# A change to a kernel

A Trainium2 kernel in raw Bass. Each change is traced through the code before it is run; then its result is given, and at the end why.

## The inputs

From the reference program:

~~~python
kernel_name = 'mk_xattn_ffn_d2_seqx_r8_51dac0'
~~~

The reference program's inputs, by name, type and shape:

~~~text
x: float32 [128, 64, 128]
ctx_1024: float32 [128, 64, 128]
L0_xattn_Wq: float32 [128, 128]
L0_xattn_bq: float32 [128]
L0_xattn_Wk: float32 [128, 128]
L0_xattn_bk: float32 [128]
L0_xattn_Wv: float32 [128, 128]
L0_xattn_bv: float32 [128]
L0_xattn_Wo: float32 [128, 128]
L0_xattn_bo: float32 [128]
L0_xattn_Wg: float32 [128, 1]
L0_xattn_ln_q_g: float32 [128]
L0_xattn_ln_q_b: float32 [128]
L0_xattn_ln_kv_g: float32 [128]
L0_xattn_ln_kv_b: float32 [128]
L0_xattn_ln_o_g: float32 [128]
L0_xattn_ln_o_b: float32 [128]
L0_ffn_w1_w: float32 [512, 128]
L0_ffn_w1_s: float32 [512]
L0_ffn_w2_w: float32 [512, 128]
L0_ffn_w2_s: float32 [512]
L0_ffn_h1_w: float32 [512, 512]
L0_ffn_h1_s: float32 [512]
L0_ffn_h2_w: float32 [512, 512]
L0_ffn_h2_s: float32 [512]
L0_ffn_w3_w: float32 [128, 512]
L0_ffn_w3_s: float32 [128]
L1_xattn_w_q: float32 [128, 128]
L1_xattn_b_q: float32 [128]
L1_xattn_w_k: float32 [128, 128]
L1_xattn_b_k: float32 [128]
L1_xattn_w_v: float32 [128, 128]
L1_xattn_b_v: float32 [128]
L1_xattn_w_o: float32 [128, 128]
L1_xattn_b_o: float32 [128]
L1_ffn_W1: float32 [128, 512]
L1_ffn_b1: float32 [512]
L1_ffn_W2: float32 [512, 128]
L1_ffn_b2: float32 [128]
~~~

## The kernel

This version passes the check below. Parts that the changes do not touch are left out, as marked.

~~~python
from contextlib import ExitStack
import concourse.bass as bass
from concourse import mybir
ALU = mybir.AluOpType
ACT = mybir.ActivationFunctionType
AX = mybir.AxisListType
F32 = mybir.dt.float32
F32R = mybir.dt.float32r
I32 = mybir.dt.int32
P = 128
EPS = 1e-5
HEADS = 16
# ... lines 13 to 16 left out
PAIR_COLS = 32
UNROLL = 4
def wait(eng, sem, count):
    if isinstance(count, int) and count <= 0:
        return
    eng.wait_ge(sem, count)
def span(i, width):
    return slice(i * width, (i + 1) * width) if isinstance(i, int) else bass.ds(i * width, width)
class Steps:
    def __init__(self, total, lead, lag, unroll):
        self.total, self.first, self.last, self.unroll = total, -lead, total + lag, unroll
        self.lo = -(-lag // unroll) * unroll
        self.hi = (total - lead) // unroll * unroll
    def run(self, eng, step):
        for j in range(self.first, self.lo):
            step(j, j % self.unroll)
        with eng.Fori(self.lo, self.hi, self.unroll) as base:
            for u in range(self.unroll):
                step(base + u, u)
        for j in range(self.hi, self.last):
            step(j, j % self.unroll)
    def on(self, i):
        return not isinstance(i, int) or 0 <= i < self.total
def column(a):
    return a.rearrange("(p a) -> p a", a=1)
def row_everywhere(a):
    return a.rearrange("(a n) -> a n", a=1).to_broadcast([P, P])
def prepare(nc, t, a):
    with ExitStack() as ctx:
        def sb(name, shape, dt=F32):
# ... lines 47 to 56 stand in the diff
        sums = sb("sums", [P, 4])
        vb = sb("vb", [P, 2])
        lo_top = sb("lo_top", [P, 1])
        vb_wide = sb("vb_wide", [P, 2, P])
# ... lines 61 to 67 stand in the diff
        v_zero = sem("v_zero")
        turned = sem("turned")
        hi_taken, lo_taken = sem("hi_taken"), sem("lo_taken")
        l1_taken = sem("l1_taken")
        lo_top_ready, lo_row_ready = sem("lo_top_ready"), sem("lo_row_ready")
# ... lines 73 to 100 stand in the diff
                         "L0_xattn_ln_kv_g", "L0_xattn_ln_kv_b", "L1_xattn_b_q", "L1_xattn_b_k", "L1_xattn_b_v"]
                for n, k in enumerate(names):
                    act.dma_start(cols[:, n:n + 1], column(a[k])).then_inc(ld_small, 16)
# ... lines 104 to 120 stand in the diff
                act.wait_ge(turned, 12)
                for n in (0, 1, 3):
                    act.activation(t.wa[:, 1, n, :], ps[:, 3, n * P:(n + 1) * P], ACT.Copy)
# ... lines 124 to 146 stand in the diff
                nc.gpsimd.affine_select(out=t.head_mask[:, :], in_=t.head_mask[:, :], compare_op=ALU.is_ge, fill=0.0,
                                        base=0, pattern=[[-HEAD_DIM, HEADS]], channel_multiplier=1).then_inc(consts_ready, 1)
# ... lines 149 to 171 stand in the diff
                    last = nc.tensor.transpose(ps[:, 3, r * P:(r + 1) * P], raw_l1[:, r, :], t.ident[:, :])
                last.then_inc(turned, 1)
                pe.wait_ge(lo_top_ready, 1)
                nc.tensor.transpose(ps_b[0:1, P:2 * P], lo_top[:, 0:1], t.ident[:, :]).then_inc(lo_row_ready, 1)
                pe.wait_ge(vb_ready, 1)
                nc.tensor.matmul(ps_r[:, 0, 0:P], vb_wide[:, 0, :], raw_l0[:, 3, :], start=True, stop=True)
                pe.wait_ge(l1_taken, 1)
                nc.tensor.matmul(ps_r[:, 1, 0:P], vb_wide[:, 1, :], t.wa[:, 1, 3, :], start=True, stop=True).then_inc(bias_row_ps, 1)
# ... lines 180 to 191 stand in the diff
                nc.vector.tensor_scalar(t.wa[:, 0, 2, :].rearrange(by_half[0], q=2, d=HEAD_DIM),
                                        raw_l0[:, 2, :].rearrange(by_half[1], q=2, d=HEAD_DIM), cols[:, 5:6], None, ALU.mult)
                nc.vector.tensor_copy(t.wa[:, 0, 3, :], raw_l0[:, 3, :])
                nc.vector.tensor_tensor(t.gate_w[:, :], cols[:, 10:11], cols[:, 3:4], ALU.mult)
                nc.vector.tensor_tensor_reduce(out=vb_wide[:, 0, :], in0=rows[:, 0, :], in1=rows[:, 1, :], scale=1.0, scalar=0.0,
                                               op0=ALU.mult, op1=ALU.add, accum_out=sums[:, 0:1]).then_inc(chain, 1)
                dve.wait_ge(chain, 1)
                nc.vector.tensor_scalar(t.gate_nb[:, :], sums[:, 0:1], -1.0, None, ALU.mult)
                dve.wait_ge(bias_ps, 1)
                nc.vector.tensor_tensor(sums[:, 1:2], ps_b[:, 0:1], cols[:, 0:1], ALU.add)
                nc.vector.tensor_tensor(t.qk_bias[:, 0, 1:2], ps_b[:, 1:2], cols[:, 1:2], ALU.add)
                nc.vector.tensor_tensor(vb[:, 0:1], ps_b[:, 2:3], cols[:, 2:3], ALU.add)
                nc.vector.tensor_copy(vb[:, 1:2], cols[:, 9:10])
                nc.vector.tensor_scalar(t.qk_bias[:, 1, 0:1], cols[:, 7:8], s, None, ALU.mult)
                nc.vector.tensor_copy(t.qk_bias[:, 1, 1:2], cols[:, 8:9]).then_inc(chain, 1)
                dve.wait_ge(chain, 2)
                nc.vector.tensor_scalar(t.qk_bias[:, 0, 0:1], sums[:, 1:2], s, None, ALU.mult)
                nc.vector.tensor_copy(vb_wide[:, :, :], vb[:, :].unsqueeze(2).to_broadcast([P, 2, P])).then_inc(vb_ready, 1)
                for g in range(11):
                    dve.wait_ge(hi_taken, g + 1)
# ... lines 212 to 218 stand in the diff
                nc.vector.tensor_reduce(out=lo_top[:, 0:1], in_=t.w_lo[:, :, :].rearrange("p g n -> p (g n)").bitcast(F32),
# ... lines 220 to 225 stand in the diff
                nc.vector.tensor_scalar(t.wa[:, 1, 0, :], t.wa[:, 1, 0, :], s, None, ALU.mult)
def attention(nc, t, layer):
    gated = layer == 0
    T = t.tiles
    steps = Steps(T, lead=5, lag=9, unroll=UNROLL)
    on = steps.on
    wq, wk, wv, wo = (t.wa[:, layer, n, :] for n in range(4))
    with ExitStack() as ctx:
        def sb(name, shape, dt=F32):
            return ctx.enter_context(nc.sbuf_tensor(f"{name}{layer}", shape, dt))
        def psum(name, n=1):
            return ctx.enter_context(nc.psum_tensor(f"{name}{layer}", [P, 512 * n], F32))
        def sem(name):
            return ctx.enter_context(nc.semaphore(f"{name}{layer}"))
        stats = sb("stats", [P, UNROLL, 2, 6])
        moments = sb("moments", [P, UNROLL, 2, 2])
        spread = sb("spread", [P, UNROLL, 3])
        rstd = sb("rstd", [P, UNROLL, 3])
        offset = sb("offset", [P, UNROLL, 2])
        normed = sb("normed", [P, UNROLL, 2, P])
        turned = sb("turned", [P, 2, 2, P])
        q_t = sb("q_t", [P, UNROLL, P])
        k_t = sb("k_t", [P, UNROLL, P])
        k_heads = sb("k_heads", [P, 2, HEADS, P])
        top = sb("top", [P, 2, HEADS])
        prob = sb("prob", [P, 2, HEADS * SEQ])
        prob_t = sb("prob_t", [P, 2, PAIRS, P])
        sums_t = sb("sums_t", [P, 2, 2, P])
        rden = sb("rden", [P, 2, PAIRS, 2])
        heads_out = sb("heads_out", [P, 2, P])
        out_t = sb("out_t", [P, 2, P])
        if gated:
# ... lines 258 to 302 left out
        closing_row = t.ln_o_b[:, :] if gated else t.bias_row[:, 1, :]
        NORMS = 2 if gated else 1
        def upto(count):
            return min(count, T) if isinstance(count, int) else count
        def rstd_step(j):
            return j + 6
        with nc.Block() as block:
            @block.tensor
            def _(pe):
                def step(j, u):
# ... lines 313 to 330 left out
                    if on(i):
# ... lines 332 to 334 left out
                        for half in range(2):
                            last = nc.tensor.transpose(ps_in[:, (2 + half) * P:(3 + half) * P], sums_t[:, s % 2, half, :], t.ident[:, :])
                        last.then_inc(sums_back, 1)
                    i, s = j + 3, (u + 3) % UNROLL
                    if on(i):
# ... lines 340 to 342 left out
                        for n in range(2):
                            last = nc.tensor.transpose(ps_in[:, n * P:(n + 1) * P], normed[:, s, n, :], t.ident[:, :])
                        last.then_inc(in_t_done, 1)
                    i, s = j - 4, u
                    if on(i):
# ... lines 348 to 350 left out
                        nc.tensor.transpose(ps_o[:, 2 * P:3 * P], heads_out[:, s % 2, :], t.ident[:, :]).then_inc(heads_t_done, 1)
                    i, s = j - 2, (u - 2) % UNROLL
                    if on(i):
                        wait(pe, prob_t_taken, i + 1)
                        wait(pe, sums_taken, i)
                        for b in range(PER_TILE):
                            for half in range(2):
                                for c in range(4):
                                    hp = 4 * half + c
                                    last = nc.tensor.matmul(
                                        ps_o[PAIR_COLS * c:PAIR_COLS * (c + 1), half * P + b * SEQ:half * P + (b + 1) * SEQ],
                                        t.v_by_pair[:, s, b * PAIRS + hp, :],
# ... lines 363 to 365 left out
                    if on(i):
                        wait(pe, exp_done, i + 1)
                        wait(pe, prob_t_taken, i)
                        for hp in range(PAIRS):
                            last = nc.tensor.transpose(ps_pt[:, hp * P:(hp + 1) * P],
                                                       prob[:, s % 2, hp * P:(hp + 1) * P], t.ident[:, :])
                        last.then_inc(prob_t_done, 1)
                    i, s = j + 2, (u + 2) % UNROLL
                    if on(i):
# ... lines 375 to 378 left out
                        for b in range(PER_TILE):
                            for h2 in range(2):
                                last = nc.tensor.matmul(
                                    ps_qkv[h2 * SEQ:(h2 + 1) * SEQ, 2 * P + b * SEQ:2 * P + (b + 1) * SEQ],
                                    turned[:, s % 2, 1, b * SEQ:(b + 1) * SEQ],
                                    wv[:, h2 * SEQ:(h2 + 1) * SEQ], start=True, stop=True)
                        if gated:
# ... lines 386 to 389 left out
            def _(act):
                def step(j, u):
                    i, s = j + 3, (u + 3) % UNROLL
                    if on(i):
                        wait(act, in_t_done, i + 1)
                        wait(act, qkv_done, i - 1)
                        nc.scalar.activation(turned[:, s % 2, :, :], ps_in[:, 0:2 * P].rearrange("p (n d) -> p n d", n=2),
                                             ACT.Copy).then_inc(in_t_taken, 1)
                    i, s = j - 4, u
                    if on(i):
# ... lines 400 to 402 left out
                        nc.scalar.activation(out_t[:, s % 2, :], ps_o[:, 2 * P:3 * P], ACT.Copy).then_inc(out_t_ready, 1)
                    i, s = j - 2, (u - 2) % UNROLL
                    if on(i):
                        wait(act, pv_done, i + 1)
                        wait(act, sums_back, i - 1)
                        nc.scalar.activation(sums_t[:, s % 2, :, :], ps_o[:, 0:2 * P].rearrange("p (n d) -> p n d", n=2),
                                             ACT.Copy).then_inc(sums_taken, 1)
                    i, s = j - 1, (u - 1) % UNROLL
                    if on(i):
                        wait(act, prob_t_done, i + 1)
                        wait(act, pv_done, i - 1)
                        nc.scalar.activation(prob_t[:, s % 2, :, :], ps_pt[:, :].rearrange("p (n d) -> p n d", n=PAIRS),
                                             ACT.Copy).then_inc(prob_t_taken, 1)
                    i, s = j + 2, (u + 2) % UNROLL
                    if on(i):
# ... lines 418 to 425 left out
                        for h2 in range(2):
                            rows = slice(h2 * SEQ, (h2 + 1) * SEQ)
                            last = nc.scalar.activation(
                                t.v_by_pair[rows, s, :, h2 * HEAD_DIM:(h2 + 1) * HEAD_DIM],
                                ps_qkv[rows, 2 * P:3 * P].rearrange("p (m d) -> p m d", d=HEAD_DIM), ACT.Copy)
                        if gated:
# ... lines 432 to 435 left out
                    if on(i):
                        wait(act, offset_ready, i + 1)
                        wait(act, in_t_done, i - 3)
                        src = (t.x[:, span(i, P)], t.ctx[:, span(i, P)])
# ... lines 440 to 442 left out
                        if not gated:
                            last = nc.scalar.activation(normed[:, s, 1, :], src[1], ACT.Copy)
# ... lines 445 to 450 left out
            def _(pool):
                def step(j, u):
# ... lines 453 to 461 left out
                    first, last = NORMS, 0
                    if on(i):
                        wait(pool, spread_ready, i + 1)
                        wait(pool, norm_ready, i - 3)
                        first, last = 0, NORMS
                    if gated and on(j - 7):
# ... lines 468 to 470 left out
                    if last:
                        nc.gpsimd.tensor_tensor(rstd[:, s, first:last], spread[:, s, first:last], t.minus_half[:, first:last],
# ... lines 473 to 478 left out
            def _(dve):
                def step(j, u):
# ... lines 481 to 486 left out
                    if gated and on(b):
                        wait(dve, y_done, b + 1)
                        wait(dve, x_done, b - 3)
                        nc.vector.tensor_tensor(y[:, sb_, :], ps_y[:, 0:P], t.bias_row[:, 0, :], ALU.add).then_inc(y_taken, 1)
                    if not gated and on(b):
                        wait(dve, y_done, b + 1)
                        wait(dve, biased, b + 1)
                        nc.vector.tensor_tensor(t.x[:, span(b, P)], ps_y[:, 0:P], t.x[:, span(b, P)], ALU.add).then_inc(y_taken, 1)
                    if on(c):
                        wait(dve, sums_back, c + 1)
                        wait(dve, in_t_taken, upto(j + 3))
                        nc.vector.reciprocal(rden[:, sc % 2, :, :], sums[:, :, 2 * HEAD_DIM:2 * HEAD_DIM + 2]).then_inc(rden_ready, 1)
                    if gated and on(b):
                        nc.vector.tensor_scalar(gate[:, sb_:sb_ + 1], gate_exp[:, span(b, 1)], 1.0, None, ALU.add).then_inc(y_chain, 1)
                        wait(dve, y_taken, b + 1)
                        nc.vector.bn_stats(y_stats[:, :], y[:, sb_, :]).then_inc(y_chain, 1)
                    if on(c):
                        wait(dve, rden_ready, c + 1)
                        wait(dve, heads_t_done, c - 1)
                        nc.vector.tensor_tensor(heads_out[:, sc % 2, :].rearrange("p (m h d) -> p m h d", h=2, d=HEAD_DIM),
                                                sums[:, :, 0:2 * HEAD_DIM].rearrange("p m (h d) -> p m h d", d=HEAD_DIM),
                                                rden[:, sc % 2, :, :].unsqueeze(3).to_broadcast([P, PAIRS, 2, HEAD_DIM]),
                                                ALU.mult).then_inc(heads_ready, 1)
                    if gated and on(b):
                        wait(dve, y_chain, 5 * b + 2)
                        nc.vector.reciprocal(gate[:, sb_:sb_ + 1], gate[:, sb_:sb_ + 1]).then_inc(y_chain, 1)
                        nc.vector.bn_aggr(y_moments[:, sb_, :], y_stats[:, :]).then_inc(y_chain, 1)
                    if gated and on(a):
                        wait(dve, rstd_ready, rstd_step(j - 1))
                        wait(dve, x_done, a)
                        nc.vector.tensor_tensor(y_scale[:, 0:1], rstd[:, sa, 2:3], gate[:, sa:sa + 1], ALU.mult)
                        nc.vector.scalar_tensor_tensor(out=y_gain[:, :], in0=y[:, sa, :], scalar=y_moments[:, sa, 0:1],
                                                       in1=t.ln_o_g[:, :], op0=ALU.subtract, op1=ALU.mult).then_inc(y2_chain, 1)
                    if gated and on(b):
# ... lines 521 to 526 stand in the diff
                            last = nc.vector.bn_stats(stats[:, sf, n, :], src[n])
                        last.then_inc(ln_chain, 1)
                    if gated and on(a):
                        wait(dve, y2_chain, a + 1)
                        wait(dve, biased, a + 1)
                        nc.vector.scalar_tensor_tensor(out=t.x[:, span(a, P)], in0=y_gain[:, :], scalar=y_scale[:, 0:1],
                                                       in1=t.x[:, span(a, P)], op0=ALU.mult, op1=ALU.add).then_inc(x_done, 1)
                    if gated and on(b):
                        wait(dve, y_chain, 5 * b + 5)
                        wait(dve, rstd_ready, rstd_step(j - 3))
                        nc.vector.tensor_scalar(spread[:, sb_, 2:3], y_tmp[:, sb_:sb_ + 1], EPS, None,
                                                ALU.add).then_inc(y_spread_ready, 1)
                    if on(k):
                        if on(f):
                            wait(dve, ln_chain, 2 * f + 1)
                            wait(dve, offset_ready, f - 3)
                        wait(dve, scores_done, k + 1)
                        nc.vector.tensor_reduce(out=top[:, u % 2, :], in_=ps_s[:, :].rearrange("p (h k) -> p h k", h=HEADS),
                                                op=ALU.max, axis=AX.X).then_inc(top_ready, 1)
                    if on(f):
                        if not on(k):
                            wait(dve, ln_chain, 2 * f + 1)
                            wait(dve, offset_ready, f - 3)
                        for n in range(NORMS):
                            last = nc.vector.bn_aggr(moments[:, sf, n, :], stats[:, sf, n, :])
                        last.then_inc(ln_chain, 1)
                    if on(j + 4):
                        wait(dve, rstd_ready, rstd_step(j - 1))
                        wait(dve, norm_ready, j + 1)
                        nc.vector.scalar_tensor_tensor(out=offset[:, u, 0:NORMS], in0=moments[:, u, 0:NORMS, 0], scalar=-1.0,
                                                       in1=rstd[:, u, 0:NORMS], op0=ALU.mult, op1=ALU.mult).then_inc(offset_ready, 1)
                    if on(f):
                        wait(dve, ln_chain, 2 * f + 2)
                        wait(dve, rstd_ready, rstd_step(j - 4))
                        if gated:
# ... lines 562 to 573 left out
def split_products(nc, out, w_hi, w_lo, x_hi, x_lo, first, last):
    if w_lo is not None:
        nc.tensor.matmul(out, w_lo, x_hi, start=first, stop=False)
    nc.tensor.matmul(out, w_hi, x_lo, start=first and w_lo is None, stop=False)
# ... lines 578 to 580 left out
def gated_feed_forward(nc, t):
    N = t.tiles // CHUNK_TILES
    steps = Steps(N, lead=2, lag=2, unroll=1)
    on = steps.on
    LEVELS = 3
    with ExitStack() as ctx:
        def sb(name, shape, dt=F32):
            return ctx.enter_context(nc.sbuf_tensor(f"g_{name}", shape, dt))
        def psum(name, n=1):
            return ctx.enter_context(nc.psum_tensor(f"g_{name}", [P, 512 * n], F32))
        def sem(name):
            return ctx.enter_context(nc.semaphore(f"g_{name}"))
# ... lines 593 to 603 left out
        ps = psum("ps", 6)
# ... lines 605 to 622 left out
        def bank(n):
            return ps[:, n * 512:(n + 1) * 512]
        def pair(o):
            return (4, 0, 2, 4)[o]
        with nc.Block() as block:
            @block.tensor
            def _(pe):
                def program(with_lo):
                    def w(g, cols):
                        return t.w_hi[:, g, cols], t.w_lo[:, g, cols] if with_lo else None
                    def turn_in(i):
                        if on(i):
                            wait(pe, norm_ready, i + 1)
                            wait(pe, x_lo_ready, i)
                            for k in range(CHUNK_TILES):
                                last = nc.tensor.transpose(ps_in[:, k * P:(k + 1) * P], normed[:, k, :], t.ident[:, :])
# ... lines 639 to 650 left out
                    def middle(i, level):
# ... lines 652 to 654 left out
                        for o in range(4):
                            if level == 1:
                                wait(pe, act_ready[2], 4 * (i - 1) + o + 1)
                            elif isinstance(i, int) and i + 1 >= N:
# ... lines 659 to 674 left out
                    def turn_back(i):
                        if on(i):
                            wait(pe, out_taken, i + 1)
                            for k in range(CHUNK_TILES):
                                last = nc.tensor.transpose(ps_out[:, k * P:(k + 1) * P], out_t[:, k * P:(k + 1) * P], t.ident[:, :])
# ... lines 680 to 695 left out
            def _(act):
                def hidden(i, level):
                    if not on(i):
                        return
                    for o in range(4):
                        wait(act, done[level], 4 * i + o + 1)
                        wait(act, lo_ready[level], 4 * i + o - 1)
                        if o < 2:
                            if level == 1:
                                wait(act, lo_ready[2], 4 * i)
                            elif isinstance(i, int) and i + 1 >= N:
# ... lines 707 to 712 left out
                def split_hi(i, level, o):
                    wait(act, act_ready[level], 4 * i + o + 1)
                    wait(act, *readers(i, level))
                    nc.scalar.activation(h_hi[level][:, o, :], h[:, o % 2, :], ACT.Copy).then_inc(hi_ready[level], 1)
                def readers(i, level):
                    if level == LEVELS - 1:
                        return out_done, i
                    return done[level + 1], 4 * i
                def take_in(i):
                    if on(i):
                        wait(act, in_t_done, i + 1)
                        wait(act, done[0], 4 * i)
                        nc.scalar.activation(x_hi[:, :], ps_in[:, :], ACT.Copy).then_inc(x_hi_ready, 1)
                def take_out(i):
                    if on(i):
                        wait(act, out_done, i + 1)
                        wait(act, back_done, i)
                        nc.scalar.activation(out_t[:, :], ps_out[:, :], ACT.Copy, scale=t.s3[:, 0:1]).then_inc(out_taken, 1)
                def silu_stage(i, after):
                    if not on(i):
                        take_out(after)
                        return
                    for o in range(4):
                        wait(act, done[0], 4 * i + o + 1)
                        wait(act, act_ready[0], 4 * i + o - 1)
                        nc.scalar.activation(silu[:, o % 2, :], bank(pair(o)), ACT.Silu,
                                             scale=t.s[:, 0, o:o + 1]).then_inc(silu_ready, 1)
                        if o > 0:
                            split_hi(i, 0, o - 1)
                        if o == 1:
                            take_out(after)
                    split_hi(i, 0, 3)
                def step(j, u):
                    take_in(j + 1)
# ... lines 747 to 752 stand in the diff
                def step(j, u):
                    if on(j + 2):
                        wait(pool, spread_ready, j + 3)
                        wait(pool, norm_ready, j + 2)
                        nc.gpsimd.tensor_tensor(rstd[:, :], spread[:, :], t.minus_half[:, 0:CHUNK_TILES], ALU.pow).then_inc(rstd_ready, 1)
                steps.run(pool, step)
            @block.vector
            def _(dve):
                def split_lo(i, level, o):
                    wait(dve, hi_ready[level], 4 * i + o + 1)
                    nc.vector.tensor_tensor(h_lo[level][:, o, :], h[:, o % 2, :], h_hi[level][:, o, :].bitcast(F32),
                                            ALU.subtract).then_inc(lo_ready[level], 1)
                def measure(i):
                    for k in range(CHUNK_TILES):
                        last = nc.vector.bn_stats(stats[:, k, :], t.x[:, span(i * CHUNK_TILES + k, P)])
                    last.then_inc(stats_chain, 1)
                    wait(dve, stats_chain, 2 * i + 1)
                def moments_of(i):
                    for k in range(CHUNK_TILES):
                        last = nc.vector.bn_aggr(moments[:, k, :], stats[:, k, :])
                    last.then_inc(stats_chain, 1)
                    wait(dve, stats_chain, 2 * i + 2)
                    wait(dve, rstd_ready, i)
                    nc.vector.tensor_scalar(spread[:, :], moments[:, :, 1], EPS, None, ALU.add).then_inc(spread_ready, 1)
                def normalise(i):
                    if not on(i):
                        return
                    wait(dve, rstd_ready, i + 1)
                    wait(dve, in_t_done, i)
                    for k in range(CHUNK_TILES):
# ... lines 783 to 789 left out
                        nc.vector.tensor_tensor(x_lo[:, :], ps_in[:, :], x_hi[:, :].bitcast(F32), ALU.subtract).then_inc(x_lo_ready, 1)
                def product_stage(i):
                    if not on(i):
                        return
                    for o in range(4):
                        wait(dve, silu_ready, 4 * i + o + 1)
                        wait(dve, *((lo_ready[0], 4 * i + o - 1) if o > 1 else (lo_ready[1], 4 * i)))
                        nc.vector.scalar_tensor_tensor(out=h[:, o % 2, :], in0=bank(pair(o) + 1), scalar=t.s[:, 1, o:o + 1],
                                                       in1=silu[:, o % 2, :], op0=ALU.mult, op1=ALU.mult).then_inc(act_ready[0], 1)
                        if o > 0:
                            split_lo(i, 0, o - 1)
                    split_lo(i, 0, 3)
                def residual(i):
                    if on(i):
                        wait(dve, back_done, i + 1)
                        nc.vector.tensor_tensor(t.x[:, span(i, CHUNK)], ps_out[:, :], t.x[:, span(i, CHUNK)], ALU.add).then_inc(x_done, 1)
                def step(j, u):
                    split_in(j + 1)
                    if on(j + 2):
                        measure(j + 2)
                    if on(j):
                        split_lo(j, 1, 0)
                    if on(j + 2):
                        moments_of(j + 2)
                    if on(j):
                        for o in range(1, 4):
                            split_lo(j, 1, o)
                    product_stage(j + 1)
                    residual(j - 1)
                    normalise(j + 2)
# ... lines 820 to 825 stand in the diff
    steps = Steps(N, lead=3, lag=3, unroll=2)
    on = steps.on
    with ExitStack() as ctx:
        def sb(name, shape, dt=F32):
            return ctx.enter_context(nc.sbuf_tensor(f"p_{name}", shape, dt))
        def psum(name, n=1):
            return ctx.enter_context(nc.psum_tensor(f"p_{name}", [P, 512 * n], F32))
        def sem(name):
            return ctx.enter_context(nc.semaphore(f"p_{name}"))
        stats = sb("stats", [P, 2, CHUNK_TILES, 6])
        moments = sb("moments", [P, 2, CHUNK_TILES, 2])
        spread = sb("spread", [P, 2, CHUNK_TILES])
        rstd = sb("rstd", [P, 2, CHUNK_TILES])
        normed = sb("normed", [P, 2, CHUNK_TILES, P])
        x_hi, x_lo = sb("x_hi", [P, 2, CHUNK], F32R), sb("x_lo", [P, 2, CHUNK], F32R)
        h = sb("h", [P, 4, CHUNK])
        h_hi, h_lo = sb("h_hi", [P, 2, 4, CHUNK], F32R), sb("h_lo", [P, 2, 4, CHUNK], F32R)
        out_t = sb("out_t", [P, 2, CHUNK])
        ps = psum("ps", 4)
        ps_in = psum("ps_in")
        ps_out = psum("ps_out", 2)
        ps_back = psum("ps_back")
        stats_chain = sem("stats_chain")
        spread_ready = sem("spread_ready")
        rstd_ready = sem("rstd_ready")
        norm_ready = sem("norm_ready")
        in_t_done = sem("in_t_done")
        x_hi_ready = sem("x_hi_ready")
        x_lo_ready = sem("x_lo_ready")
        up_done = sem("up_done")
# ... lines 856 to 865 left out
        with nc.Block() as block:
            @block.tensor
            def _(pe):
                def step(j, u):
                    if on(j):
                        wait(pe, x_lo_ready, j + 1)
                        for o in range(4):
                            cols = slice(o * P, (o + 1) * P)
                            wait(pe, h_ready, 4 * (j - 1) + o + 1)
                            last = split_products(nc, bank(ps, o), t.f1_hi[:, 0, cols], t.f1_lo[:, 0, cols],
# ... lines 876 to 878 left out
                    if on(i):
                        wait(pe, norm_ready, i + 1)
                        wait(pe, x_lo_ready, i)
                        for k in range(CHUNK_TILES):
                            last = nc.tensor.transpose(ps_in[:, k * P:(k + 1) * P], normed[:, s, k, :], t.ident[:, :])
                        last.then_inc(in_t_done, 1)
                    i, s = j - 1, 1 - u
                    if on(i):
                        wait(pe, lo_ready, 4 * i + 4)
                        wait(pe, out_taken, i - 1)
                        for c in range(4):
                            cols = slice(c * P, (c + 1) * P)
                            last = split_products(nc, bank(ps_out, s), t.f1_hi[:, 1, cols], t.f1_lo[:, 1, cols],
# ... lines 892 to 894 left out
                    if on(i):
                        wait(pe, out_taken, i + 1)
                        wait(pe, x_done, i)
                        for k in range(CHUNK_TILES):
                            last = nc.tensor.transpose(ps_back[:, k * P:(k + 1) * P], out_t[:, s, k * P:(k + 1) * P], t.ident[:, :])
# ... lines 900 to 902 left out
            def _(act):
                def step(j, u):
                    i, s = j - 2, u
                    if on(i):
                        wait(act, out_done, i + 1)
                        wait(act, back_done, i - 1)
                        nc.scalar.activation(out_t[:, s, :], bank(ps_out, s), ACT.Identity, bias=t.b2[:, 0:1]).then_inc(out_taken, 1)
                    if on(j):
                        wait(act, out_done, j - 1)
                    for o in range(5):
                        if on(j) and o < 4:
                            wait(act, up_done, 4 * j + o + 1)
                            wait(act, lo_ready, 4 * j + o - 3)
                            nc.scalar.activation(h[:, o, :], bank(ps, o), ACT.Relu, bias=t.b1[:, o:o + 1]).then_inc(h_ready, 1)
                        if on(j) and o > 0:
                            wait(act, h_ready, 4 * j + o)
                            nc.scalar.activation(h_hi[:, u, o - 1, :], h[:, o - 1, :], ACT.Copy).then_inc(hi_ready, 1)
                        i, s = j + 1, 1 - u
                        if on(i) and o == 2:
                            wait(act, in_t_done, i + 1)
                            wait(act, up_done, 4 * (i - 1))
                            nc.scalar.activation(x_hi[:, s, :], ps_in[:, :], ACT.Copy).then_inc(x_hi_ready, 1)
# ... lines 925 to 982 left out
            def _(sp):
                xs = t.x[:, :].rearrange("p (t d) -> p t d", d=P)
                with sp.Fori(0, N) as i:
                    wait(sp, x_done, i + 1)
                    sp.dma_start(t.out.rearrange("(t b) s d -> (b s) t d", b=PER_TILE)[:, bass.ds(i * CHUNK_TILES, CHUNK_TILES), :],
                                 xs[:, bass.ds(i * CHUNK_TILES, CHUNK_TILES), :]).then_inc(stored, 16)
                sp.wait_ge(stored, 16 * N)
class Tensors:
    pass
def two_layer_xattn_ffn(nc, a, out):
    with ExitStack() as ctx:
        def sb(name, shape, dt=F32):
            return ctx.enter_context(nc.sbuf_tensor(name, shape, dt))
        t = Tensors()
        t.out = out
        t.tiles = a["x"].shape[0] // PER_TILE
        t.x = sb("x_res", [P, t.tiles * P])
        t.ctx = sb("ctx_res", [P, t.tiles * P])
        t.ident = sb("ident", [P, P])
        t.head_mask = sb("head_mask", [P, HEADS])
        t.minus_half = sb("minus_half", [P, 4])
        t.v_by_pair = sb("v_by_pair", [P, UNROLL, PER_TILE * PAIRS, PAIR_COLS])
        t.wa = sb("wa", [P, 2, 4, P])
        t.qk_bias = sb("qk_bias", [P, 2, 2])
        t.bias_row = sb("bias_row", [P, 2, P])
        t.ln_o_g = sb("ln_o_g", [P, P])
        t.ln_o_b = sb("ln_o_b", [P, P])
        t.gate_w = sb("gate_w", [P, 1])
        t.gate_nb = sb("gate_nb", [P, 1])
        t.w_hi = sb("w_hi", [P, 11, 512], F32R)
        t.w_lo = sb("w_lo", [P, 11, 512], F32R)
# ... lines 1014 to 1019 stand in the diff
        t.b2 = sb("b2", [P, 1])
        prepare(nc, t, a)
        attention(nc, t, 0)
        gated_feed_forward(nc, t)
        attention(nc, t, 1)
        plain_feed_forward(nc, t)
def kernel(**inputs):
    import numpy as np
    import concourse.bacc as bacc
    from concourse.bass_utils import run_bass_kernel_spmd
    nc = bacc.Bacc("TRN2", target_bir_lowering=False, num_devices=1)
    arrays, args = {}, {}
    for name, value in inputs.items():
        array = np.ascontiguousarray(value)
        arrays[f"in_{name}"] = array
        args[name] = nc.dram_tensor(f"in_{name}", array.shape, mybir.dt.from_np(array.dtype), kind="ExternalInput").ap()
    x = inputs["x"]
    out = nc.dram_tensor("out_x", x.shape, F32, kind="ExternalOutput").ap()
    two_layer_xattn_ffn(nc, args, out)
    r = run_bass_kernel_spmd(nc, [arrays], core_ids=[0])
    return r.results[0]["out_x"]
~~~

## The check

Each version is built for the chip and then run in the instruction-level simulator with its race detector on. The run must end, and the outputs must be finite and agree with the reference within bounds. A version can fail by a data race, a semaphore race, a deadlock, NaN or inf, wrong values, a read of memory that it has not written, or a refusal by the build. The simulator fills memory that was never written with NaN and refuses most reads of bytes that still belong to an earlier tile.

## Change 1, to the kernel above

~~~diff
--- before.py
+++ after.py
@@ -47,10 +47,12 @@
             return ctx.enter_context(nc.sbuf_tensor(name, shape, dt))
         def sem(name):
             return ctx.enter_context(nc.semaphore(name))
-        raw = sb("raw_ffn0", [P, 11, 4, P])
+        raw_up = sb("raw_up", [P, 2, 4, P])
+        raw_mid = sb("raw_mid", [P, 2, 4, 512])
+        raw_down = sb("raw_down", [P, 512])
         raw_l1 = sb("raw_l1", [P, 4, P])
         raw_l0 = sb("raw_l0", [P, 4, P])
-        raw_w1 = sb("raw_w1", [P, 4, P])
+        raw_w1 = sb("raw_w1", [P, 512])
         raw_w2 = sb("raw_w2", [P, 4, P])
         cols = sb("cols", [P, 11])
         rows = sb("rows", [P, 2, P])
@@ -61,7 +63,8 @@
         ps = ctx.enter_context(nc.psum_tensor("prep_ps", [P, 4, 512], F32))
         ps_b = ctx.enter_context(nc.psum_tensor("prep_ps_b", [P, 512], F32))
         ps_r = ctx.enter_context(nc.psum_tensor("prep_ps_r", [P, 2, 512], F32))
-        ld_small, ld_l, ld_x, ld_c = sem("ld_small"), sem("ld_l"), sem("ld_x"), sem("ld_c")
+        ld_small, ld_rows = sem("ld_small"), sem("ld_rows")
+        ld_l, ld_l1 = sem("ld_l"), sem("ld_l1")
         ld_raw = [sem(f"ld_raw{g}") for g in range(5)]
         ld_w = sem("ld_w")
         ident_zero, ident_ready, consts_ready = sem("ident_zero"), sem("ident_ready"), sem("consts_ready")
@@ -73,28 +76,30 @@
         bias_ps, bias_row_ps = sem("bias_ps"), sem("bias_row_ps")
         vb_ready = sem("vb_ready")
         chain = sem("prep_chain")
-        scaled = sem("prep_scaled")
-        XQ = 4
-        NT = t.tiles // XQ
-        GROUPS = [("w1", 0), ("w2", 0)] + [("h1", c) for c in range(4)] + [("h2", c) for c in range(4)] + [("w3", 0)]
         with nc.Block() as block:
             @block.sync
             def _(sp):
-                sp.dma_start(raw_l0[:, 0, :], a["L0_xattn_Wq"]).then_inc(ld_l, 16)
-                sp.dma_start(raw_l0[:, 1, :], a["L0_xattn_Wk"]).then_inc(ld_l, 16)
-                sp.dma_start(raw_l0[:, 2, :], a["L0_xattn_Wv"]).then_inc(ld_l, 16)
-                sp.dma_start(raw_l0[:, 3, :], a["L0_xattn_Wo"]).then_inc(ld_l, 16)
-                for n, k in enumerate(("w_q", "w_k", "w_v", "w_o")):
-                    sp.dma_start(raw_l1[:, n, :], a[f"L1_xattn_{k}"]).then_inc(ld_l, 16)
                 xv = a["x"].rearrange("(t b) s d -> (b s) t d", b=PER_TILE)
                 cv = a["ctx_1024"].rearrange("(t b) s d -> (b s) t d", b=PER_TILE)
                 xs = t.x[:, :].rearrange("p (t d) -> p t d", d=P)
                 cs = t.ctx[:, :].rearrange("p (t d) -> p t d", d=P)
-                for n in range(XQ):
-                    sp.dma_start(xs[:, n * NT:(n + 1) * NT, :], xv[:, n * NT:(n + 1) * NT, :]).then_inc(ld_x, 16)
-                    sp.dma_start(cs[:, n * NT:(n + 1) * NT, :], cv[:, n * NT:(n + 1) * NT, :]).then_inc(ld_c, 16)
-                sp.wait_ge(ld_x, 16 * XQ)
-                sp.wait_ge(ld_c, 16 * XQ)
+                def load_tiles(first, last):
+                    sp.dma_start(xs[:, first:last, :], xv[:, first:last, :]).then_inc(t.tiles_loaded, 16)
+                    sp.dma_start(cs[:, first:last, :], cv[:, first:last, :]).then_inc(t.tiles_loaded, 16)
+                for n, k in enumerate(("Wq", "Wk", "Wv", "Wo")):
+                    sp.dma_start(raw_l0[:, n, :], a[f"L0_xattn_{k}"]).then_inc(ld_l, 16)
+                for n, k in enumerate(("w1", "w2", "h1", "h2")):
+                    rows_in = a[f"L0_ffn_{k}_w"].rearrange("(r p) i -> p r i", p=P)
+                    dst = raw_up[:, n, :, :] if n < 2 else raw_mid[:, n - 2, :, :]
+                    sp.dma_start(dst, rows_in).then_inc(ld_raw[n], 16)
+                sp.dma_start(raw_down[:, :], a["L0_ffn_w3_w"]).then_inc(ld_raw[4], 16)
+                for n, k in enumerate(("w_q", "w_k", "w_v", "w_o")):
+                    sp.dma_start(raw_l1[:, n, :], a[f"L1_xattn_{k}"]).then_inc(ld_l1, 16)
+                load_tiles(0, t.load_steps[1])
+                sp.dma_start(raw_w1[:, :], a["L1_ffn_W1"]).then_inc(ld_w, 16)
+                sp.dma_start(raw_w2[:, :, :], a["L1_ffn_W2"].rearrange("(c p) o -> p c o", p=P)).then_inc(ld_w, 16)
+                for first, last in zip(t.load_steps[1:], t.load_steps[2:] + [t.tiles]):
+                    load_tiles(first, last)
             @block.scalar
             def _(act):
                 names = ["L0_xattn_bq", "L0_xattn_bk", "L0_xattn_bv", "L0_xattn_ln_q_g", "L0_xattn_ln_q_b",
@@ -104,17 +109,6 @@
                 act.dma_start(cols[:, 10:11], a["L0_xattn_Wg"]).then_inc(ld_small, 16)
                 act.dma_start(rows[:, 0, :], row_everywhere(a["L0_xattn_Wg"].rearrange("d a -> (d a)"))).then_inc(ld_small, 16)
                 act.dma_start(rows[:, 1, :], row_everywhere(a["L0_xattn_ln_q_b"])).then_inc(ld_small, 16)
-                act.dma_start(t.bias_row[:, 0, :], row_everywhere(a["L0_xattn_bo"])).then_inc(ld_small, 16)
-                act.dma_start(t.bias_row[:, 1, :], row_everywhere(a["L1_xattn_b_o"])).then_inc(ld_small, 16)
-                act.dma_start(t.ln_o_g[:, :], row_everywhere(a["L0_xattn_ln_o_g"])).then_inc(ld_small, 16)
-                act.dma_start(t.ln_o_b[:, :], row_everywhere(a["L0_xattn_ln_o_b"])).then_inc(ld_small, 16)
-                for n, k in enumerate(("w1_s", "w2_s", "h1_s", "h2_s")):
-                    act.dma_start(t.s[:, n, :], a[f"L0_ffn_{k}"].rearrange("(o p) -> p o", p=P),
-                                  allow_slow_non_contiguous=True).then_inc(ld_small, 16)
-                act.dma_start(t.s3[:, :], column(a["L0_ffn_w3_s"])).then_inc(ld_small, 16)
-                act.dma_start(t.b1[:, :], a["L1_ffn_b1"].rearrange("(o p) -> p o", p=P),
-                              allow_slow_non_contiguous=True).then_inc(ld_small, 16)
-                act.dma_start(t.b2[:, :], column(a["L1_ffn_b2"])).then_inc(ld_small, 16)
                 for g in range(11):
                     act.wait_ge(turned, g + 1)
                     act.activation(t.w_hi[:, g, :], ps[:, g % 4, :], ACT.Copy).then_inc(hi_taken, 1)
@@ -124,23 +118,13 @@
                 act.activation(t.wa[:, 1, 2, :].rearrange("p (q c d) -> p q c d", q=2, d=HEAD_DIM),
                                ps[:, 3, 2 * P:3 * P].rearrange("p (c q d) -> p q c d", q=2, d=HEAD_DIM), ACT.Copy).then_inc(l1_taken, 1)
                 act.wait_ge(ld_w, 32)
-                act.activation(t.f1_hi[:, 0, :], raw_w1[:, :, :], ACT.Copy)
+                act.activation(t.f1_hi[:, 0, :], raw_w1[:, :], ACT.Copy)
                 act.activation(t.f1_hi[:, 1, :], raw_w2[:, :, :], ACT.Copy).then_inc(hi_taken, 1)
             @block.gpsimd
             def _(pool):
-                pool.dma_start(raw[:, 0, :, :], a["L0_ffn_w1_w"].rearrange("(r p) i -> p r i", p=P)).then_inc(ld_raw[0], 16)
-                pool.dma_start(raw[:, 1, :, :], a["L0_ffn_w2_w"].rearrange("(r p) i -> p r i", p=P)).then_inc(ld_raw[1], 16)
-                for g0, k, s in ((2, "h1_w", 2), (6, "h2_w", 3)):
-                    for c in range(4):
-                        pool.dma_start(raw[:, g0 + c, :, :], a[f"L0_ffn_{k}"][:, c * P:(c + 1) * P]
-                                       .rearrange("(r p) i -> p r i", p=P)).then_inc(ld_raw[s], 16)
-                pool.dma_start(raw[:, 10, :, :], a["L0_ffn_w3_w"].rearrange("p (c i) -> p c i", i=P)).then_inc(ld_raw[4], 16)
-                pool.dma_start(raw_w1[:, :, :], a["L1_ffn_W1"].rearrange("p (o i) -> p o i", i=P)).then_inc(ld_w, 16)
-                pool.dma_start(raw_w2[:, :, :], a["L1_ffn_W2"].rearrange("(c p) o -> p c o", p=P)).then_inc(ld_w, 16)
                 nc.gpsimd.memset(t.ident[:, :], 0.0).then_inc(ident_zero, 1)
                 nc.gpsimd.memset(t.head_mask[:, :], 1.0).then_inc(ident_zero, 1)
                 nc.gpsimd.memset(t.minus_half[:, :], -0.5)
-                nc.gpsimd.memset(t.v_by_pair[:, :, :, :], 0.0).then_inc(v_zero, 1)
                 pool.wait_ge(ident_zero, 2)
                 nc.gpsimd.affine_select(out=t.ident[:, :], in_=t.ident[:, :], compare_op=ALU.not_equal, fill=1.0,
                                         base=0, pattern=[[-1, P]], channel_multiplier=1).then_inc(ident_ready, 1)
@@ -149,23 +133,38 @@
                 pool.wait_ge(consts_ready, 1)
                 nc.gpsimd.affine_select(out=t.head_mask[:, :], in_=t.head_mask[:, :], compare_op=ALU.is_ge, fill=0.0,
                                         base=HEAD_DIM - 1, pattern=[[HEAD_DIM, HEADS]], channel_multiplier=-1).then_inc(consts_ready, 1)
+                pool.dma_start(t.bias_row[:, 0, :], row_everywhere(a["L0_xattn_bo"])).then_inc(ld_rows, 16)
+                pool.dma_start(t.bias_row[:, 1, :], row_everywhere(a["L1_xattn_b_o"])).then_inc(ld_rows, 16)
+                pool.dma_start(t.ln_o_g[:, :], row_everywhere(a["L0_xattn_ln_o_g"])).then_inc(ld_rows, 16)
+                pool.dma_start(t.ln_o_b[:, :], row_everywhere(a["L0_xattn_ln_o_b"])).then_inc(ld_rows, 16)
+                for n, k in enumerate(("w1_s", "w2_s", "h1_s", "h2_s")):
+                    pool.dma_start(t.s[:, n, :], a[f"L0_ffn_{k}"].rearrange("(o p) -> p o", p=P),
+                                   allow_slow_non_contiguous=True).then_inc(t.scales_loaded, 16)
+                pool.dma_start(t.s3[:, :], column(a["L0_ffn_w3_s"])).then_inc(t.scales_loaded, 16)
+                pool.dma_start(t.b1[:, :], a["L1_ffn_b1"].rearrange("(o p) -> p o", p=P),
+                               allow_slow_non_contiguous=True).then_inc(t.scales_loaded, 16)
+                pool.dma_start(t.b2[:, :], column(a["L1_ffn_b2"])).then_inc(t.scales_loaded, 16)
+                pool.wait_ge(ld_rows, 64)
             @block.tensor
             def _(pe):
-                pe.wait_ge(ld_l, 128)
-                pe.wait_ge(ld_small, 16 * 24)
+                pe.wait_ge(ld_l, 64)
+                pe.wait_ge(ld_small, 16 * 13)
                 nc.tensor.matmul(ps_b[:, 0:1], raw_l0[:, 0, :], cols[:, 4:5], start=True, stop=True)
                 nc.tensor.matmul(ps_b[:, 1:2], raw_l0[:, 1, :], cols[:, 6:7], start=True, stop=True)
                 nc.tensor.matmul(ps_b[:, 2:3], raw_l0[:, 2, :], cols[:, 6:7], start=True, stop=True).then_inc(bias_ps, 1)
                 pe.wait_ge(ident_ready, 1)
                 for g in range(11):
-                    which = g if g < 2 else 2 if g < 6 else 3 if g < 10 else 4
-                    pe.wait_ge(ld_raw[which], 64 if which in (2, 3) else 16)
+                    matrix = g if g < 2 else 2 + (g - 2) // 4
+                    blocks = [raw_up[:, g, r, :] if g < 2 else raw_down[:, r * P:(r + 1) * P] if g == 10
+                              else raw_mid[:, matrix - 2, r, (g - 2) % 4 * P:((g - 2) % 4 + 1) * P] for r in range(4)]
+                    pe.wait_ge(ld_raw[matrix], 16)
                     if g >= 4:
                         pe.wait_ge(hi_taken, g - 3)
                         pe.wait_ge(lo_taken, g - 3)
                     for r in range(4):
-                        last = nc.tensor.transpose(ps[:, g % 4, r * P:(r + 1) * P], raw[:, g, r, :], t.ident[:, :])
+                        last = nc.tensor.transpose(ps[:, g % 4, r * P:(r + 1) * P], blocks[r], t.ident[:, :])
                     last.then_inc(turned, 1)
+                pe.wait_ge(ld_l1, 64)
                 pe.wait_ge(hi_taken, 8)
                 pe.wait_ge(lo_taken, 8)
                 for r in range(4):
@@ -180,12 +179,13 @@
             @block.vector
             def _(dve):
                 s = float(HEAD_DIM) ** -0.5
+                nc.vector.memset(t.v_by_pair[:, :, :, :], 0.0).then_inc(v_zero, 1)
                 dve.wait_ge(v_zero, 1)
                 for h2 in range(2):
                     c0 = 2 * HEAD_DIM + h2
                     nc.vector.memset(t.v_by_pair[h2 * SEQ:(h2 + 1) * SEQ, :, :, c0:c0 + 1], 1.0)
-                dve.wait_ge(ld_l, 128)
-                dve.wait_ge(ld_small, 16 * 24)
+                dve.wait_ge(ld_l, 64)
+                dve.wait_ge(ld_small, 16 * 13)
                 nc.vector.tensor_scalar(t.wa[:, 0, 0, :], raw_l0[:, 0, :], cols[:, 3:4], s, ALU.mult, ALU.mult)
                 nc.vector.tensor_scalar(t.wa[:, 0, 1, :], raw_l0[:, 1, :], cols[:, 5:6], None, ALU.mult)
                 by_half = "p (q c d) -> p q c d", "p (c q d) -> p q c d"
@@ -212,7 +212,7 @@
                     nc.vector.tensor_tensor(t.w_lo[:, g, :], ps[:, g % 4, :], t.w_hi[:, g, :].bitcast(F32), ALU.subtract).then_inc(lo_taken, 1)
                 dve.wait_ge(lo_taken, 11)
                 dve.wait_ge(hi_taken, 12)
-                nc.vector.tensor_tensor(t.f1_lo[:, 0, :], raw_w1[:, :, :].rearrange("p o i -> p (o i)"),
+                nc.vector.tensor_tensor(t.f1_lo[:, 0, :], raw_w1[:, :],
                                         t.f1_hi[:, 0, :].bitcast(F32), ALU.subtract)
                 nc.vector.tensor_tensor(t.f1_lo[:, 1, :], raw_w2[:, :, :].rearrange("p o i -> p (o i)"),
                                         t.f1_hi[:, 1, :].bitcast(F32), ALU.subtract)
@@ -220,6 +220,7 @@
                                         op=ALU.max, axis=AX.X, apply_absolute_value=True).then_inc(lo_top_ready, 1)
                 dve.wait_ge(lo_row_ready, 1)
                 nc.vector.tensor_reduce(out=t.lo_bits[0:1, 0:1], in_=ps_b[0:1, P:2 * P], op=ALU.max, axis=AX.X)
+                dve.wait_ge(ld_rows, 64)
                 dve.wait_ge(bias_row_ps, 1)
                 nc.vector.tensor_tensor(t.bias_row[:, 0, :], t.bias_row[:, 0, :], ps_r[:, 0, 0:P], ALU.add)
                 nc.vector.tensor_tensor(t.bias_row[:, 1, :], t.bias_row[:, 1, :], ps_r[:, 1, 0:P], ALU.add)
@@ -521,6 +522,8 @@
                         wait(dve, y_chain, 5 * b + 4)
                         nc.vector.tensor_scalar(y_tmp[:, sb_:sb_ + 1], y_moments[:, sb_, 1:2], gate[:, sb_:sb_ + 1], gate[:, sb_:sb_ + 1],
                                                 ALU.mult, ALU.mult).then_inc(y_chain, 1)
+                    if gated and isinstance(f, int) and f in t.load_steps:
+                        wait(dve, t.tiles_loaded, 32 * (t.load_steps.index(f) + 1))
                     if on(f):
                         src = (t.x[:, span(f, P)], t.ctx[:, span(f, P)])
                         for n in range(NORMS):
@@ -747,6 +750,7 @@
                     hidden(j, 1)
                     silu_stage(j + 1, after=j - 1)
                     hidden(j, 2)
+                wait(act, t.scales_loaded, 16 * 7)
                 steps.run(act, step)
             @block.gpsimd
             def _(pool):
@@ -820,6 +824,7 @@
                     if on(j):
                         for o in range(4):
                             split_lo(j, 2, o)
+                wait(dve, t.scales_loaded, 16 * 7)
                 steps.run(dve, step)
 def plain_feed_forward(nc, t):
     N = t.tiles // CHUNK_TILES
@@ -1014,6 +1019,9 @@
         t.lo_bits = sb("lo_bits", [P, 1])
         t.f1_hi = sb("f1_hi", [P, 2, 512], F32R)
         t.f1_lo = sb("f1_lo", [P, 2, 512], F32R)
+        t.tiles_loaded = ctx.enter_context(nc.semaphore("tiles_loaded"))
+        t.scales_loaded = ctx.enter_context(nc.semaphore("scales_loaded"))
+        t.load_steps = [0, 8, 16]
         t.s = sb("s", [P, 4, 4])
         t.s3 = sb("s3", [P, 1])
         t.b1 = sb("b1", [P, 4])
~~~

### Trace

1. The hunks, in order.
   - Buffers: `raw` becomes `raw_up`, `raw_mid`, `raw_down`; `raw_w1` becomes `[P, 512]`.
   - Semaphores: `ld_x`, `ld_c` go; `ld_rows`, `ld_l1` come; `scaled`, `XQ`, `NT`, `GROUPS` go.
   - SP queue: carries L0 weights, ffn weights, L1 weights and three calls of `load_tiles` on `t.tiles_loaded`; the two final waits go.
   - ACT queue: loses the row, scale and bias loads; reads `raw_w1[:, :]`.
   - Pool: loses the weight loads and the `v_by_pair` memset; gains the row loads (`ld_rows`) and small loads (`t.scales_loaded`).
   - PE: waits of 64 on `ld_l`, 208 on `ld_small`; `blocks` indexing; a wait on `ld_l1`.
   - DVE in `prepare`: does the `v_by_pair` memset, new counts, a wait on `ld_rows`.
   - Attention DVE: a wait on `tiles_loaded` at f in `[0, 8, 16]`.
   - Gated FFN: ACT and DVE wait for `scales_loaded`.
   - `two_layer_xattn_ffn`: two semaphores and `load_steps`.

2. Sizes. The old `raw` holds 11*4*128*4 = 22528 bytes per partition. The new three hold 4096 + 16384 + 2048 = 22528. `raw_w1` is 2048 in both forms. Space does not change.

3. Does the new block indexing keep the same matrices? For g = 0, 1 the source is `raw_up[:, g, r, :]`, loaded from w1 and w2 by `(r p) i -> p r i`. For g = 2, `matrix` is 2 and the block is `raw_mid[:, 0, r, 0:128]`; for g = 7 it is `raw_mid[:, 1, r, 128:256]`; this is column block c of row block r, as before. For g = 10, `matrix` is 2 + 8//4 = 4 and the block is `raw_down[:, r*128:(r+1)*128]`, the old `(c i)` split. `ld_raw[matrix]` gets one DMA of 16 and the wait is 16. All indices agree.

4. Counts of the one-shot loads. `ld_l` has four DMAs, 64. `ld_l1` has four, 64, and PE waits for it before transposing `raw_l1`. `ld_small`: ten names fill columns 0 to 9, then Wg into column 10 and two rows, 13 DMAs, 208 = 16 * 13. `ld_rows`: four, 64. `scales_loaded`: 4 + 1 + 1 + 1 = 7, 112. `ld_w`: two, 32. Every wait here asks for the total of its semaphore, so the order of completion does not matter.

5. Who reads the moved loads? DVE reads `t.bias_row` after `dve.wait_ge(ld_rows, 64)`. `t.ln_o_g` and `t.ln_o_b` are covered by the same wait, and by `pool.wait_ge(ld_rows, 64)` at the end of Pool's program. `t.s` and `t.s3` are read by ACT and DVE in the gated stage, each after `wait(..., t.scales_loaded, 16 * 7)`. `t.b1` and `t.b2` are read by ACT in the plain stage, after ACT's own earlier wait. `raw_w1` on DVE is read after `hi_taken` reaches 12, whose last increment ACT makes after `act.wait_ge(ld_w, 32)`. These close.

6. `v_by_pair`. DVE now zeroes it, increments `v_zero`, waits for 1, then writes the ones columns. The wait stands between two writes of one engine, so the overlap is ordered. The reads come in the attention block.

7. Does anything in `prepare` leave a temporary buffer with a DMA in flight when the context is closed? `raw_up`, `raw_mid`, `raw_down`, `raw_l0`, `raw_l1`, `raw_w1`, `raw_w2`, `cols` and `rows` are all waited for in full. The DMAs that can outlive the block write `t.x` and `t.ctx`, which live in the outer context, as do both new semaphores.

8. The tile loads. `load_steps` is `[0, 8, 16]`. The calls are `load_tiles(0, 8)`, `load_tiles(8, 16)` and `load_tiles(16, t.tiles)`. Each issues two DMAs, all `.then_inc(t.tiles_loaded, 16)`. So six DMAs add 96 to one semaphore. SP waits between none of them; the removed lines were SP's only waits for these loads.

9. The attention waits. `wait(dve, t.tiles_loaded, 32 * (index + 1))` gives 32 at f = 0, 64 at f = 8, 96 at f = 16. The definition of f is left out; with lead 5 and `offset` at j + 4, f = j + 5 fits. `lo` is -(-9 // 4) * 4 = 12, so the prologue runs j = -5 to 11, f = 0 to 16, all plain integers. All three waits are then issued before the hardware loop, and later f need none. Placement is sound on that reading.

10. Can the wait for 32 be met by other increments than those of tiles 0 to 7? At the time DVE reaches f = 0, up to six DMAs are in flight on the semaphore. The Trainium skill's DMA page says that completion is not FIFO per issuing engine, and that two in-flight DMAs sharing a semaphore let a later one's early engine completions fill an earlier one's count. Suppose `x` of tiles 0 to 7 gives 16, `ctx` of tiles 0 to 7 gives 15, and one engine of the `x` load of tiles 8 to 15 gives 1. The value is 32 and a share of `ctx` has not landed. DVE then runs `bn_stats(stats[:, sf, n, :], src[n])` with `src` taken from `t.x` and `t.ctx`.

11. Does another line order the first pair before the second? Between the first and second call SP issues `raw_w1` and `raw_w2`, with no wait. ACT's `act.wait_ge(ld_w, 32)` covers those two loads only, and being later on the SP queue proves nothing about the earlier ones, by the same page. The block boundary after `prepare` has no printed wait on `tiles_loaded`; SP finishing its program does not wait for a DMA that it issued. Nothing closes the suspicion. The wait for 64 has the same defect against the third pair; the wait for 96 is a total and is sound.

12. Readers on other engines. ACT's `normed` reads `src` after `offset_ready`, which follows the DVE statistics, so they inherit the same defect and add none. The Pool lines that bias `t.x` are left out.

13. Weighing. The index, shape, size and total-count checks close. What remains are the partial waits at 32 and 64 on a semaphore that six unordered DMAs raise: different increments can satisfy them, on the first attention step. The unguarded read of `t.x` and `t.ctx` is the consequence, so a data race report is the second possibility. No cycle of waits appears. The forecast is a semaphore race on `tiles_loaded`, with the remaining doubt on whether DMAs of one queue are taken as ordered by the detector.

Verdict before the run: it fails with a semaphore race (chance of passing: 24 in 100).

### Result

The version failed with a semaphore race.

~~~text
SemaphoreRace: DVE (I-2937) waits for semaphore $100 tiles_loaded >= 64, which can be met by SP (I-69) (incremented it to 48), SP (I-70) (incremented it to 64) and also by SP (I-71) (incremented it to 80), SP (I-72) (incremented it to 96): on hardware the wait may pass after either.
~~~

## Trying a fix

Steps 8, 10 and 11 found this fault; the message shows it at the wait for 64, where I-71 and I-72 compete with I-69 and I-70. Each pair of `load_tiles` needs its own semaphore, waited for to its total of 32, which mends the wait for 32 as well.

~~~diff
--- before.py
+++ after.py
@@ -85,6 +85,7 @@
                 cs = t.ctx[:, :].rearrange("p (t d) -> p t d", d=P)
                 def load_tiles(first, last):
-                    sp.dma_start(xs[:, first:last, :], xv[:, first:last, :]).then_inc(t.tiles_loaded, 16)
-                    sp.dma_start(cs[:, first:last, :], cv[:, first:last, :]).then_inc(t.tiles_loaded, 16)
+                    loaded = t.tiles_loaded[t.load_steps.index(first)]
+                    sp.dma_start(xs[:, first:last, :], xv[:, first:last, :]).then_inc(loaded, 16)
+                    sp.dma_start(cs[:, first:last, :], cv[:, first:last, :]).then_inc(loaded, 16)
                 for n, k in enumerate(("Wq", "Wk", "Wv", "Wo")):
                     sp.dma_start(raw_l0[:, n, :], a[f"L0_xattn_{k}"]).then_inc(ld_l, 16)
@@ -524,5 +525,5 @@
                                                 ALU.mult, ALU.mult).then_inc(y_chain, 1)
                     if gated and isinstance(f, int) and f in t.load_steps:
-                        wait(dve, t.tiles_loaded, 32 * (t.load_steps.index(f) + 1))
+                        wait(dve, t.tiles_loaded[t.load_steps.index(f)], 32)
                     if on(f):
                         src = (t.x[:, span(f, P)], t.ctx[:, span(f, P)])
@@ -1020,7 +1021,7 @@
         t.f1_hi = sb("f1_hi", [P, 2, 512], F32R)
         t.f1_lo = sb("f1_lo", [P, 2, 512], F32R)
-        t.tiles_loaded = ctx.enter_context(nc.semaphore("tiles_loaded"))
+        t.load_steps = [0, 8, 16]
+        t.tiles_loaded = [ctx.enter_context(nc.semaphore(f"tiles_loaded{n}")) for n in range(len(t.load_steps))]
         t.scales_loaded = ctx.enter_context(nc.semaphore("scales_loaded"))
-        t.load_steps = [0, 8, 16]
         t.s = sb("s", [P, 4, 4])
         t.s3 = sb("s3", [P, 1])
~~~

Each of the three semaphores gets exactly two increments of 16, so a wait for 32 needs both loads of its pair, and no later load can fill the count. The loads stay in flight across the blocks as intended. Two more semaphores are held throughout, a small addition. The main doubt is a second fault in left-out lines, such as Pool's biasing of `t.x` if it does not follow the DVE statistics. Chance of passing: 87 in 100.

The patched version passed the check.

The run confirms the list of three semaphores: each wait for 32 is now its semaphore's whole total, which cures the fault; the patched version was not run on a chip. It gives up no overlap, only two more semaphores. "which mends the wait for 32 as well" goes too far: no message named that wait, and the full `ld_w` count likely ordered it already. The doubt about Pool's biasing rested on left-out lines.

## Why change 1 failed

The rule that decides the case is in the message, and the Trainium skill's DMA page agrees: a DMA's 16 counts up to sixteen engines that finish separately, and DMAs in flight on one semaphore can fill each other's count. Before the change `sp.wait_ge(ld_x, 16 * XQ)` and `sp.wait_ge(ld_c, 16 * XQ)` asked for whole totals inside `prepare`.

A chip could be harmed: an engine that runs ahead can supply counts while another still writes tiles 8 to 15, and `bn_stats` could then read stale `t.x` or `t.ctx`. That page reports such stale reads on trn2; this kernel was not run there.

The trace in hindsight. The deciding steps are 8 and 11: six DMAs, no SP wait between them, and "The wait for 64 has the same defect against the third pair".

Step 10's "a share of `ctx` has not landed" likely fails at 32. DVE has passed `dve.wait_ge(hi_taken, 12)`, hence `ld_w` 32. With 128 partitions these loads likely use all 16 engines, and each increment lands after that engine's earlier writes, the first pair's counts included.

So step 11's "proves nothing about the earlier ones, by the same page" goes too far: the page says that of a later k = 1 DMA. Step 13's "on the first attention step" does not match the result: the reported wait is 64, at f = 8. By the same ordering, step 11's "Nothing closes the suspicion" and step 13's "partial waits at 32 and 64" likely hold for 64 alone.

Step 9's f rests on left-out lines. The result settles the detector doubt for 64.

To carry over. When a change splits one load into several on a shared DMA semaphore, check each wait below the total for later increments that can already be in flight, and for an ordering that makes the earlier ones certain by then.
